# A change to a kernel

A Trainium2 kernel in raw Bass. Each change is traced through the code before it is run; then its result is given, and at the end why.

## The inputs

From the reference program:

~~~python
kernel_name = 'mk_adj_preln_d2_adj_r2_b6f35d'
~~~

The reference program's inputs, by name, type and shape:

~~~text
x: float32 [16, 512, 384]
adj: bool [16, 512, 512]
L0_gnn_W: float32 [12, 384, 32]
L0_gnn_b: float32 [32]
L0_gnn_w_src: float32 [12, 32, 1]
L0_gnn_w_dst: float32 [12, 32, 1]
L0_gnn_H_w: float32 [384, 384]
L0_gnn_H_b: float32 [384]
L1_gnn_Wq: float32 [384, 384]
L1_gnn_bq: float32 [384]
L1_gnn_Wk: float32 [384, 384]
L1_gnn_bk: float32 [384]
L1_gnn_Wv: float32 [384, 384]
L1_gnn_bv: float32 [384]
L1_gnn_Wf: float32 [384, 384]
L1_gnn_bf: float32 [384]
~~~

## The kernel

This version passes the check below. Parts that the changes do not touch are left out, as marked.

~~~python
from contextlib import ExitStack
import concourse.bass as bass
from concourse import mybir
F32, F32R, BF16, U8 = mybir.dt.float32, mybir.dt.float32r, mybir.dt.bfloat16, mybir.dt.uint8
ALU = mybir.AluOpType
ACT = mybir.ActivationFunctionType
AX_X = mybir.AxisListType.X
P = 128
NBATCH, N, D = 16, 512, 384
NT = N // P
KT = D // P
GH, GE = 12, 32
PAIRS = GH // 2
G_RING = 4
AH, AE = 6, 64
APAIRS = AH // 2
EPS = 1e-5
SLOPE = 0.2
NEG = -9.0e15
class Batch:
    def __init__(self, j, c):
        self.j, self.c = j, c
        self.parity = c % 2
    @property
    def index(self):
        return self.j * 2 + self.c
    def half(self):
        return self.j + self.c // 2
class Steps:
    def __init__(self, sem, per_batch):
        self.sem, self.per_batch = sem, per_batch
        self.credit = 2 * per_batch
    def done(self, batch, n):
        return batch.j * (2 * self.per_batch) + ((batch.c + 2) * self.per_batch + n)
# ... lines 35 to 38 left out
    def sem(self, batch):
        return self.sems[batch.parity]
    def done(self, batch):
        return batch.half() * (16 * self.count) + 32 * self.count
# ... lines 43 to 47 left out
        att, front, ahead = (Batch(0, c + i) if c + i < NBATCH else None for i in range(3))
# ... lines 49 to 52 left out
        att, front, pre = (Batch(0, c + i) if c + i < NBATCH else None for i in range(3))
        slot(att, front, Batch(0, c - 1) if c > 0 else None, pre)
RAW = D + GH + 1
FIRST, SECOND = Batch(0, 0), Batch(0, 1)
# ... lines 57 to 62 left out
LAST = NBATCH - 1
class LayerEnd:
    def __init__(self, nc, ctx):
        def sb(name, shape, dt=F32):
            return ctx.enter_context(nc.sbuf_tensor("a_" + name, shape, dt))
        def sem(name):
            return ctx.enter_context(nc.semaphore("a_" + name))
# ... lines 70 to 72 left out
        self.ident = sb("ident", [P, P])
# ... lines 74 to 77 left out
        self.gate = sb("gate", [P, NT, D])
        self.h0 = sb("h0", [P, NT, D])
# ... lines 80 to 93 left out
        self.w_hi = [self.at(f"a_w_hi{i}", [P, KT, D], F32R, i * weight) for i in range(4)]
        self.w_lo = [self.at(f"a_w_lo{i}", [P, KT, D], F32R, (4 + i) * weight) for i in range(4)]
        self.stage = [self.at(f"a_stage{i}", [P, KT, D], F32, (8 + i) * weight) for i in range(2)]
        part = 4 * APAIRS * N
# ... lines 98 to 114 left out
        self.weights_in, self.consts_in = [sem(f"weights_in{i}") for i in range(4)], sem("consts_in")
        self.const_hi, self.const_lo = sem("const_hi"), sem("const_lo")
        self.bias_made = sem("bias_made")
        self.alone_sp, self.alone_dve, self.alone_pool = sem("alone_sp"), sem("alone_dve"), sem("alone_pool")
# ... lines 119 to 122 left out
        self.x_in = Steps(sem("x_in"), 16)
# ... lines 124 to 126 left out
        self.gate_done = steps("gate_done", 1)
# ... lines 128 to 138 left out
        self.front_bank = [ctx.enter_context(nc.psum_tensor(f"a_ps_f{i}", [P, 512], F32)) for i in range(2)]
# ... lines 140 to 154 left out
    sp.dma_start(le.gate[:, :, :], parts["gate"][b.index, :, :, :]).then_inc(le.gate_in.sem, 16)
    sp.dma_start(le.h0[:, :, :], parts["h0"][b.index, :, :, :]).then_inc(le.h0_in.sem, 16)
# ... lines 157 to 216 left out
def norm_relu(act, le, f, tiles=range(NT)):
# ... lines 218 to 237 left out
def norm_stats(dve, le, f, tiles=range(NT)):
# ... lines 239 to 262 left out
        mm = pe.transpose(le.front_bank[k % 2][:, t * P:(t + 1) * P], le.h1[:, t, k * P:(k + 1) * P], le.ident[:, :])
# ... lines 264 to 271 left out
HALF = (slice(0, P // 2), slice(P // 2, P))
# ... lines 273 to 286 left out
        own, to = HALF[a], HALF[1 - a if i == 0 else a]
# ... lines 288 to 307 left out
    cols = slice(g * P, (g + 1) * P)
    for k in range(KT):
        for m, (lhs, rhs) in enumerate(((le.w_hi[i], le.hT_hi), (le.w_hi[i], le.hT_lo), (le.w_lo[i], le.hT_hi))):
# ... lines 311 to 329 left out
def graph_phase(nc, block, le, stored, x, adj, w, w_src, w_dst, h_w, h_b, parts, g_rows, x1,
                w_q, w_k, w_v, w_f, b_qkv, b_g):
    with ExitStack() as ctx:
        def sb(name, shape, dt=F32):
            return ctx.enter_context(nc.sbuf_tensor("g_" + name, shape, dt))
        def sem(name):
            return ctx.enter_context(nc.semaphore("g_" + name))
        def steps(name, per_batch):
            return Steps(sem(name), per_batch)
        ident, minus_half = le.ident, le.minus_half
        assert nc.sbuf_base == le.end
        hT_hi, hT_lo = sb("hT_hi", [P, KT, N], F32R), sb("hT_lo", [P, KT, N], F32R)
        w_hi, w_lo = sb("w_hi", [P, KT, D], F32R), sb("w_lo", [P, KT, D], F32R)
        hw_hi, hw_lo = sb("hw_hi", [P, KT, D], F32R), sb("hw_lo", [P, KT, D], F32R)
        tile = 4 * NT * D
        xin = [le.at(f"g_xin{i}", [P, NT, D], F32, i * tile) for i in range(2)]
        h0 = [le.at(f"g_h0_{i}", [P, NT, D], F32, (2 + i) * tile) for i in range(2)]
# ... lines 347 to 355 left out
        identb = sb("identb", [P, P], BF16)
        wsd = sb("wsd", [P, KT, P])
        ones_r = sb("ones_r", [P, P], F32R)
        hb_rows = sb("hb_rows", [P, D], F32R)
        hb32 = sb("hb32", [P, D])
# ... lines 361 to 368 left out
        gate = sb("gate", [P, NT, D])
# ... lines 370 to 373 left out
        g_all = sb("g_all", [P, 2 * G_RING, N])
        prob = sb("prob", [P, 8, N])
        flat_prob = prob[:, :, :].rearrange("p a n -> p (a n)")
        stage = flat_prob[:, 0:2 * KT * D].rearrange("p (i k n) -> p i k n", i=2, k=KT)
        oT = [sb(f"oT{i}", [P, N]) for i in range(2)]
        lone = [sb(f"lone{i}", [P, NT]) for i in range(2)]
        dn = sb("dn", [P, NT, GH])
        raw = [sb(f"raw{i}", [P, NT, RAW]) for i in range(2)]
# ... lines 382 to 388 stand in the diff
        alone_sp, alone_dve, alone_pool = sem("alone_sp"), sem("alone_dve"), sem("alone_pool")
        x_in = Transfers([sem("x_in0"), sem("x_in1")])
        adj_in = Transfers([sem("adj_in0"), sem("adj_in1")])
        h0_out, raw_out, gate_out, hmean_out = stored.h0_out, stored.raw_out, stored.gate_out, stored.hmean_out
        g_out = Steps(sem("g_out"), 16)
        g_in = [Steps(sem(f"g_in{pr}"), 16) for pr in range(PAIRS)]
# ... lines 395 to 412 left out
        z_ready = steps("z_ready", NT)
        gate_done = steps("gate_done", NT)
# ... lines 415 to 432 left out
        front_uses = (
# ... lines 434 to 439 left out
            + [(("z", t), (gate_done, t + 1)) for t in range(NT)]
# ... lines 441 to 443 left out
        place = {use[0]: n for n, use in enumerate(front_uses)}
        def bank(name, i=0):
            return ps_f[place[(name, i)] % 3]
        def wait_bank(pe, batch, name, i=0):
# ... lines 448 to 453 stand in the diff
        @block.sync
        def _(sp):
            for t in (x_in, adj_in, h0_out, raw_out):
                for s in t.sems:
                    sp.sem_inc(s, t.credit)
# ... lines 459 to 466 stand in the diff
                for src, at in ((w_src, 0), (w_dst, 32), (w_dst, 64)):
                    cols = flat[GE * r:GE * (r + 1), r + at:r + at + 2 * (P + 4) + 1:P + 4]
                    sp.dma_start(cols, src.rearrange("(q r) e o -> r e (q o)", r=4)[r, :, :],
                                 allow_slow_non_contiguous=True).then_inc(consts_in, 16)
            sp.dma_start(hb32[0:1, :], h_b.rearrange("(o n) -> o n", o=1)).then_inc(consts_in, 16)
            sp.dma_start(hb32[32:33, :], h_b.rearrange("(o n) -> o n", o=1)).then_inc(consts_in, 16)
            def load(batch):
                p = batch.parity
                sp.wait_ge(adj_cast.sem, adj_cast.done(batch, -NT))
# ... lines 476 to 481 stand in the diff
                             ).then_inc(x_in.sem(batch), 16)
            def store_h0(batch):
                sp.wait_ge(h0_done.sem, h0_done.done(batch, NT))
                sp.sem_inc(alone_sp, 1)
                sp.dma_start(parts["h0"][batch.index, :, :, :], h0[batch.parity][:, :, :]
                             ).then_inc(h0_out.sem(batch), 16)
            def store_gate(batch):
                sp.wait_ge(gate_done.sem, gate_done.done(batch, NT))
                sp.sem_inc(alone_sp, 1)
                sp.dma_start(parts["gate"][batch.index, :, :, :], gate[:, :, :]).then_inc(gate_out.sem, 16)
                sp.wait_ge(hm_done.sem, hm_done.done(batch, 1))
                sp.sem_inc(alone_sp, 1)
                sp.dma_start(parts["hmean"][batch.index, :, :], hmean[0:1, :]).then_inc(hmean_out.sem, 16)
            def store_raw(batch):
                sp.wait_ge(final_done.sem, final_done.done(batch, 2))
                sp.sem_inc(alone_sp, 1)
                sp.dma_start(parts["raw"][batch.index, :, :, :], raw[batch.parity][:, :, :]
                             ).then_inc(raw_out.sem(batch), 16)
            def store_g(batch):
                sp.wait_ge(grow_done.sem, grow_done.done(batch, 1))
                sp.sem_inc(alone_sp, 1)
                sp.dma_start(g_rows[batch.parity, :, :], g_row[0:GH, :]).then_inc(g_out.sem, 16)
                sp.wait_ge(g_out.sem, g_out.done(batch, 16))
                sp.sem_inc(alone_sp, 1)
            def spread_g(batch, pr):
                sp.wait_ge(prob_done.sem, prob_done.done(batch, 8 * (pr - G_RING + 1)))
                sp.sem_inc(alone_sp, 1)
# ... lines 509 to 574 left out
        def _(pool):
# ... lines 576 to 591 left out
            def slot(att, f, tail, ahead):
# ... lines 593 to 595 left out
                if at == 2:
                    pool.wait_ge(le.consts_in, 16 * 2)
                    pool.tensor_scalar(le.bias1[:, :], le.bias1[:, :], 1.0, None, ALU.add).then_inc(le.bias_made, 1)
# ... lines 599 to 616 left out
        def _(act):
            def load_consts():
                act.dma_start(le.b_cols[:, :, :], b_qkv[:, :, :]).then_inc(le.consts_in, 16)
                act.dma_start(le.bias1[:, :], b_g.rearrange("(o n) -> o n", o=1).broadcast_to([P, D])
                              ).then_inc(le.consts_in, 16)
            for s in (adj_cast, h0_done, hi_done, adjT_done, cshi_done, th_done, hs_done, gate_done,
                      hm_done, thT_done, qbrow_done, grow_done, qb_done, oT_done, raw_done):
                act.sem_inc(s.sem, s.credit)
# ... lines 625 to 635 stand in the diff
                act.wait_ge(adjT_ready.sem, adjT_ready.done(f, 0))
                act.wait_ge(lone_done.sem, lone_done.done(f, 0))
# ... lines 638 to 640 left out
            def front_norm(f):
# ... lines 642 to 644 left out
                for t in range(NT):
                    act.activation(h0[f.parity][:, t], xin[f.parity][:, t], ACT.Relu, bias=shift[:, t:t + 1],
                                   scale=rstd[:, t:t + 1]).then_inc(h0_done.sem, 1)
            def front_transposed(f):
                act.wait_ge(z_ready.sem, z_ready.done(f, 0))
# ... lines 650 to 656 left out
            def front_colsum(f):
                act.wait_ge(hi_done.sem, hi_done.done(f, KT))
                act.wait_ge(hm_ready.sem, hm_ready.done(f, 0))
                act.activation(cs_hi[:, :, :], colsum[:, :].unsqueeze(2).broadcast_to([P, KT, P]),
                               ACT.Identity, scale=1.0 / N).then_inc(cshi_done.sem, 1)
            def front_h(f, *tiles):
                act.wait_ge(thT_ready.sem, thT_ready.done(f, 0))
                act.wait_ge(h2_done.sem, h2_done.done(f, 0))
                for t in tiles:
                    act.wait_ge(h_ready.sem, h_ready.done(f, t + 1))
                    act.activation(th[:, t], bank("h", t)[:, 0:D], ACT.Tanh).then_inc(th_done.sem, 1)
                    act.activation(hs[:, t], bank("h", t)[:, 0:D], ACT.Copy).then_inc(hs_done.sem, 1)
            def front_thT(f):
                act.wait_ge(rows_ready.sem, rows_ready.done(f, 0))
                for k in range(KT):
                    act.wait_ge(thT_ready.sem, thT_ready.done(f, k + 1))
                    act.activation(thT[:, k], bank("thT", k)[:, :], ACT.Copy).then_inc(thT_done.sem, 1)
            def gates(f):
# ... lines 675 to 681 stand in the diff
                act.wait_ge(hm_ready.sem, hm_ready.done(f, 1))
                act.activation(hmean[:, :], bank("hm")[:, 0:D], ACT.Copy).then_inc(hm_done.sem, 1)
            def front_adjT(f):
                act.wait_ge(prob_done.sem, prob_done.done(f, -GH * NT))
                for t in range(NT):
                    act.wait_ge(adjT_ready.sem, adjT_ready.done(f, t + 1))
                    act.activation(adjT[f.parity][:, t], bank("adjT", t)[:, 0:N // 2].bitcast(BF16), ACT.Copy
                                   ).then_inc(adjT_done.sem, 1)
            def front_rows(f):
# ... lines 691 to 695 left out
                act.activation(g_row[0:GH, :], s_clip[0:GH, :], ACT.Exp, bias=ext[0:GH, 6:7],
                               scale=1.0 - SLOPE).then_inc(grow_done.sem, 1)
                act.wait_ge(qbT_ready.sem, qbT_ready.done(f, 0))
                act.activation(qb_rows[32:32 + GH, :], rows[32:32 + GH, :], ACT.Exp,
                               bias=ext[32:32 + GH, 2:3], scale=SLOPE - 1.0).then_inc(qbrow_done.sem, 1)
                act.activation(qb_rows[64:64 + GH, :], rows[64:64 + GH, :], ACT.Exp,
                               bias=ext[64:64 + GH, 3:4]).then_inc(qbrow_done.sem, 1)
            def front_qb(f):
# ... lines 704 to 707 left out
                act.activation(qb[f.parity][:, :, :], turned[:, :, 32:76], ACT.Copy).then_inc(qb_done.sem, 1)
# ... lines 709 to 719 left out
            def lead(at, pr):
# ... lines 721 to 734 left out
                if at == LAST and pr in (2, 3):
                    first_qk_hi(act, le, pr - 2)
                if (at, pr) == (LAST, 4):
                    double_keys(act, le, FIRST, 0)
                if at == LAST and pr >= 4:
# ... lines 740 to 745 stand in the diff
                    if tail is not None and pr == 0:
                        turned(tail, PAIRS - 1)
                    if att is not None and pr == 0:
                        mean(att)
# ... lines 750 to 755 stand in the diff
                        act.wait_ge(prob_used.sem, prob_used.done(att, 8 * (pr + 1)))
                        act.wait_ge(out_ready.sem, out_ready.done(att, pr - 1))
                        act.activation(oT[pr % 2][:, :], ps_o[pr % 2][:, :], ACT.Copy
                                       ).then_inc(oT_done.sem, 1)
# ... lines 760 to 765 stand in the diff
        def _(pe):
            for s in (le.hT_ready, le.qk_ready, hT_ready, adjT_ready, h_ready, z_ready, hm_ready, thT_ready, rows_ready, qbT_ready,
# ... lines 768 to 776 stand in the diff
                    terms += [(a_hi, b_hi), (a_hi, b_lo), (a_lo, b_hi)]
                if bias is not None:
                    terms.append(bias)
                for n, (lhs, rhs) in enumerate(terms):
                    mm = pe.matmul(out, lhs, rhs, start=n == 0, stop=n == len(terms) - 1)
                return mm
            def front_transpose(f):
                for k in range(KT):
                    wait_bank(pe, f, "hT", k)
                    for t in range(NT):
                        pe.wait_ge(h0_done.sem, h0_done.done(f, t + 1))
                        mm = pe.transpose(bank("hT", k)[:, t * P:(t + 1) * P],
                                          h0[f.parity][:, t, k * P:(k + 1) * P], ident[:, :])
                    mm.then_inc(hT_ready.sem, 1)
# ... lines 791 to 796 stand in the diff
                        mm = pe.transpose(out[:, t * P:(t + 1) * P], adjb[:, t, m * P:(m + 1) * P],
                                          identb[:, :])
                    mm.then_inc(adjT_ready.sem, 1)
# ... lines 800 to 817 stand in the diff
                wait_bank(pe, f, "hm")
                split_product(bank("hm")[:, 0:D], [(cs_hi[:, k], cs_lo[:, k], w_hi[:, k], w_lo[:, k])
                                                   for k in range(KT)]).then_inc(hm_ready.sem, 1)
            def front_thT(f):
                for k in range(KT):
                    wait_bank(pe, f, "thT", k)
                    for t in range(NT):
                        pe.wait_ge(th_done.sem, th_done.done(f, t + 1))
                        mm = pe.transpose(bank("thT", k)[:, t * P:(t + 1) * P], th[:, t, k * P:(k + 1) * P],
                                          ident[:, :])
                    mm.then_inc(thT_ready.sem, 1)
# ... lines 829 to 834 stand in the diff
            def front_qbT(f):
                wait_bank(pe, f, "qbT")
                pe.wait_ge(qbrow_done.sem, qbrow_done.done(f, 2))
                for t in range(NT):
                    mm = pe.transpose(bank("qbT")[:, t * P:(t + 1) * P], qb_rows[:, t * P:(t + 1) * P],
                                      ident[:, :])
                mm.then_inc(qbT_ready.sem, 1)
# ... lines 842 to 844 left out
            def turn(b, pr):
                pe.wait_ge(oT_done.sem, oT_done.done(b, pr + 1))
                pe.wait_ge(raw_done.sem, raw_done.done(b, 2 * pr))
                for t in range(NT):
                    mm = pe.transpose(ps_t[:, t], oT[pr % 2][:, t * P:(t + 1) * P], ident[:, :])
                mm.then_inc(out_ready.sem, 1)
            def lead(pr):
# ... lines 852 to 854 left out
                if pr in (2, 3):
# ... lines 856 to 862 stand in the diff
                    mean(att)
                for pr in range(PAIRS):
# ... lines 865 to 870 stand in the diff
                                h = 2 * pr + a
                                n = 8 * pr + 2 * m + a
                                pe.wait_ge(prob_done.sem, prob_done.done(att, n + 1))
                                pe.matmul(ps_o[pr % 2][64 * a:64 * a + GE + 1, :],
                                          h2[att.parity][:, m, h], prob[:, n % 8],
                                          start=m == 0, stop=m == NT - 1).then_inc(prob_used.sem, 1)
                    if att is not None and pr > 0:
                        turn(att, pr - 1)
# ... lines 879 to 884 stand in the diff
        @block.vector
        def _(dve):
# ... lines 887 to 891 left out
            dve.memset(qb_rows[:, :], 0.0).then_inc(const_lo, 1)
# ... lines 893 to 908 stand in the diff
                for t in range(NT):
                    dve.bn_stats(stats[:, t], xin[p][:, t]).then_inc(stat_done.sem, 1)
# ... lines 911 to 917 left out
                dve.tensor_scalar(mv[:, :, 1], mv[:, :, 1], EPS, None, ALU.add).then_inc(var_eps.sem, 1)
# ... lines 919 to 923 left out
            def front_transposed(f):
                dve.wait_ge(z_ready.sem, z_ready.done(f, 0))
# ... lines 926 to 998 left out
            def lead(at, pr):
# ... lines 1000 to 1013 left out
                if (at, pr) == (LAST, 5):
                    weight_lo(dve, le, 2)
                    weight_lo(dve, le, 3)
            def slot(att, f, tail, ahead):
                at = None if att is None else att.index
                for pr in range(PAIRS):
                    for part in range(4):
# ... lines 1021 to 1026 stand in the diff
                            probabilities(att, pr, part)
                        if part == 2 and pr == 1 and tail is not None:
# ... lines 1029 to 1031 left out
def dense_phase(nc, block, le, stored, x, parts, x1, rdn_rows, adj, b_f, out):
    with ExitStack() as ctx:
        def sb(name, shape, dt=F32):
            return ctx.enter_context(nc.sbuf_tensor("a_" + name, shape, dt))
        def sem(name):
            return ctx.enter_context(nc.semaphore("a_" + name))
        def steps(name, per_batch):
            return Steps(sem(name), per_batch)
        ident, w_hi, w_lo, b_cols = le.ident, le.w_hi, le.w_lo, le.b_cols
# ... lines 1041 to 1050 left out
        rdn_all = [sb(f"rdn_all{i}", [P, N]) for i in range(2)]
        context = sb("context", [P, N])
        bf_all = sb("bf_all", [P, D])
        res = sb("res", [P, NT, D])
        c_hi = [sb(f"c_hi{i}", [P, APAIRS, N], F32R) for i in range(2)]
        c_lo = [sb(f"c_lo{i}", [P, APAIRS, N], F32R) for i in range(2)]
        def psum(name, dims=(512,)):
            return ctx.enter_context(nc.psum_tensor("a_" + name, [P, *dims], F32))
        ps_s = [psum(f"ps_s{i}") for i in range(2)]
        ps_p = [psum(f"ps_p{i}") for i in range(2)]
        ps_o = psum("ps_o")
        ps_m = psum("ps_m")
        ps_f = le.front_bank
        bf_in, rdn_clear = sem("bf_in"), sem("rdn_clear")
        alone_sp, alone_dve, alone_pool = le.alone_sp, le.alone_dve, le.alone_pool
        hT_ready, h1_done = le.hT_ready, le.h1_done
        mask_done = le.mask_done
# ... lines 1068 to 1073 stand in the diff
        score_ready = steps("score_ready", AH * NT)
        max_done = steps("max_done", AH * NT)
        exp_done = steps("exp_done", AH * NT)
        probT_ready = steps("probT_ready", AH * NT)
        probT_act = steps("probT_act", APAIRS * NT)
        probT_dve = steps("probT_dve", APAIRS * NT)
        av_done = steps("av_done", APAIRS * 2 * NT)
        rdn_done = steps("rdn_done", APAIRS)
# ... lines 1082 to 1088 stand in the diff
        f_ready = steps("f_ready", NT)
        res_done = steps("res_done", NT)
        front_uses = (
            [(("hT", k), (hi_done, k + 1), (lo_done, k + 1)) for k in range(KT)]
            + [(("qk", n), (qk_hi, 2 * n + 2), (qk_lo, 2 * n + 2)) for n in range(2 * (APAIRS - 1))]
            + [(("v", t), (v_done, t + 1)) for t in range(NT)]
            + [(("qk", n), (qk_hi, 2 * n + 2), (qk_lo, 2 * n + 2)) for n in range(2 * (APAIRS - 1), 2 * APAIRS)]
        )
        place = {use[0]: n for n, use in enumerate(front_uses)}
        def bank(name, i):
            return ps_f[place[(name, i)] % 2]
        def wait_bank(pe, batch, name, i):
            n = place[(name, i)]
            last = n - 2 if n >= 2 else max(m for m in range(len(front_uses)) if m % 2 == n)
# ... lines 1103 to 1108 stand in the diff
        TRANSPOSE_AT = {6: (0, 1), 7: (2,)}
        PROJECT_AT = {6: 0, 7: 1, 10: 2, 11: 3}
# ... lines 1111 to 1120 left out
        END = Batch(0, NBATCH - 1)
# ... lines 1122 to 1131 left out
        def prob_slot(b, g, t, a):
            return 8 * ((b.parity + g) % 2) + 2 * t + a
# ... lines 1134 to 1136 left out
        def _(sp):
            for s in (res_in, out_stored, rdn_out, *rdn_in):
                sp.sem_inc(s.sem, s.credit)
# ... lines 1140 to 1170 stand in the diff
            def make_mask(f):
                pool.wait_ge(le.adj_in.sem, le.adj_in.done(f, 16))
                pool.wait_ge(max_done.sem, max_done.done(f, -AH * NT))
# ... lines 1174 to 1179 stand in the diff
                    gather(pool, le, pre, 1)
                if f is not None:
                    norm_rstd(pool, le, f)
                if pre is not None:
# ... lines 1184 to 1193 stand in the diff
                    for t in range(NT):
                        blend(pool, le, pre, t)
                    add_guest(pool, le, pre)
            make_mask(FIRST)
            add_guest(pool, le, SECOND)
            pool.wait_ge(stored.raw_out.sem(END), stored.raw_out.done(END))
# ... lines 1200 to 1202 left out
        def _(act):
            for s in (v_done, exp_done, probT_act, chi_done):
                act.sem_inc(s.sem, s.credit)
            def front_transposed(f, k):
# ... lines 1207 to 1209 left out
                act.activation(hT_hi[:, k], bank("hT", k)[:, :], ACT.Identity).then_inc(hi_done.sem, 1)
# ... lines 1211 to 1215 left out
            def values(f, t):
                act.wait_ge(av_done.sem, av_done.done(f, -2 * E))
                act.wait_ge(v_ready.sem, v_ready.done(f, t + 1))
                act.activation(v[f.parity][:, t], bank("v", t)[:, 0:D], ACT.Copy).then_inc(v_done.sem, 1)
            def store_rdn(b, g):
                act.wait_ge(turned_done.sem, turned_done.done(b, g + 1))
                act.sem_inc(alone_act, 1)
                for i in range(NT):
                    act.dma_start(rdn_rows[g, :, 32 * i:32 * (i + 1)], rdnT[32 * i:32 * i + 2 * NT, :]
                                  ).then_inc(rdn_out.sem, 16)
            def spread_rdn(b, g):
                act.wait_ge(ctx_done.sem, ctx_done.done(b, (0, -1, 1)[g]))
# ... lines 1228 to 1236 stand in the diff
                act.activation(c_hi[b.parity][:, g], context[:, :], ACT.Identity, bias=b_cols[:, 2, g:g + 1]
                               ).then_inc(chi_done.sem, 1)
            def exponentials(b, e, a):
# ... lines 1240 to 1242 left out
                act.wait_ge(max_done.sem, max_done.done(b, 2 * e + a + 1))
                act.wait_ge(rdn_done.sem, rdn_done.done(b, g - APAIRS + 1))
                act.activation(tile, tile, ACT.Exp, bias=neg_max[:, h, t:t + 1],
                               scale=-1.0, accum_out=den[:, h, t:t + 1]).then_inc(exp_done.sem, 1)
# ... lines 1247 to 1291 left out
        def _(pe):
            for s in (v_ready, score_ready, probT_ready, av_done, f_ready):
                pe.sem_inc(s.sem, s.credit)
            def split_product(out, pairs):
                terms = []
                for a_hi, a_lo, b_hi, b_lo in pairs:
                    terms += [(a_hi, b_hi), (a_hi, b_lo), (a_lo, b_hi)]
                for n, (lhs, rhs) in enumerate(terms):
                    mm = pe.matmul(out, lhs, rhs, start=n == 0, stop=n == len(terms) - 1)
                return mm
            def front_transpose(f, k):
                wait_bank(pe, f, "hT", k)
                for t in range(NT):
                    pe.wait_ge(h1_done.sem, h1_done.done(f, t + 1))
                    mm = pe.transpose(bank("hT", k)[:, t * P:(t + 1) * P],
                                      h1[:, t, k * P:(k + 1) * P], ident[:, :])
                mm.then_inc(hT_ready.sem, 1)
            def front_qk(f, n):
# ... lines 1310 to 1314 left out
                cols = slice(g * P, (g + 1) * P)
# ... lines 1316 to 1318 left out
            def values(f, t):
# ... lines 1320 to 1322 left out
                cols = slice(t * P, (t + 1) * P)
# ... lines 1324 to 1326 left out
            def scores(b, e):
# ... lines 1328 to 1332 left out
                cols = slice(t * P, (t + 1) * P)
                at = score_slot(b, g)
                for a in range(2):
                    pe.wait_ge(max_done.sem, max_done.done(b, 2 * e + a - 1))
# ... lines 1337 to 1340 left out
            def turn_prob(b, n):
# ... lines 1342 to 1344 left out
                for a, evacuated in enumerate((probT_act, probT_dve)):
                    pe.wait_ge(evacuated.sem, evacuated.done(b, n))
                    for t in range(NT):
                        mm = pe.transpose(ps_p[a][:, t * P:(t + 1) * P],
                                          prob[:, prob_slot(b, g, t, a), m * P:(m + 1) * P], ident[:, :])
                    mm.then_inc(probT_ready.sem, 1)
            def attend(b, n):
# ... lines 1352 to 1355 left out
                for a, evacuated in enumerate((probT_act, probT_dve)):
                    h = 2 * g + a
                    pe.wait_ge(evacuated.sem, evacuated.done(b, n + 1))
# ... lines 1359 to 1364 stand in the diff
                pe.wait_ge(res_done.sem, res_done.done(b, t))
                cols = slice(t * P, (t + 1) * P)
                c = b.parity
                split_product(ps_m[:, 0:D], [(c_hi[c][:, k, cols], c_lo[c][:, k, cols], w_hi[3][:, k], w_lo[3][:, k])
                                             for k in range(KT)]).then_inc(f_ready.sem, 1)
            def slot(att, f, tail, pre):
                for e in range(E):
# ... lines 1372 to 1375 left out
                        turn_prob(*entry)
# ... lines 1377 to 1384 stand in the diff
                        for n in OWN_QK_AT.get(e, ()):
# ... lines 1386 to 1391 left out
            pe.wait_ge(stored.raw_done.sem, stored.raw_done.done(END, 2 * PAIRS))
# ... lines 1393 to 1395 left out
        def _(dve):
# ... lines 1397 to 1406 left out
            def row_max(b, e, a):
# ... lines 1408 to 1414 left out
                dve.tensor_tensor_reduce(out=prob[:, prob_slot(b, g, t, a)], in0=ps_s[a][:, :],
                                         in1=mask[b.parity][:, t],
                                         scale=-1.0 / AE ** 0.5, scalar=3.0e38, op0=ALU.add, op1=ALU.min,
                                         accum_out=neg_max[:, h, t:t + 1]).then_inc(max_done.sem, 1)
# ... lines 1419 to 1422 left out
            def invert(b, g):
# ... lines 1424 to 1427 left out
                dve.wait_ge(rdn_done.sem, rdn_done.done(b, g + 1))
# ... lines 1429 to 1435 stand in the diff
                dve.tensor_tensor(context[:, :], ps_o[:, :], rdn_all[g % 2][:, :], ALU.mult).then_inc(ctx_done.sem, 1)
            def context_lo(b, g):
                dve.wait_ge(chi_done.sem, chi_done.done(b, g + 1))
                dve.wait_ge(ctx_done.sem, ctx_done.done(b, g + 1))
                dve.wait_ge(f_ready.sem, f_ready.done(b, -NT))
                dve.scalar_tensor_tensor(out=c_lo[b.parity][:, g], in0=context[:, :], scalar=b_cols[:, 2, g:g + 1],
                                         in1=c_hi[b.parity][:, g], op0=ALU.add, op1=ALU.subtract
                                         ).then_inc(clo_done.sem, 1)
# ... lines 1444 to 1450 stand in the diff
                        front_qk(att, n)
# ... lines 1452 to 1484 left out
def build(nc, x, adj, g_w, g_b, g_w_src, g_w_dst, g_h_w, g_h_b,
# ... lines 1486 to 1494 left out
    x1 = scratch("x1_scratch", [NBATCH, N, D])
    rdn_rows = scratch("rdn_rows_scratch", [APAIRS, 2 * NT, P])
    g_rows = scratch("g_rows_scratch", [2, GH, N])
    with ExitStack() as ctx:
        def sem(name):
            return ctx.enter_context(nc.semaphore("g_" + name))
        def steps(name, per_batch):
            return Steps(sem(name), per_batch)
        le, stored = LayerEnd(nc, ctx), Parts(sem, steps)
# ... lines 1504 to 1530 left out
~~~

## The check

Each version is built for the chip and then run in the instruction-level simulator with its race detector on. The run must end, and the outputs must be finite and agree with the reference within bounds. A version can fail by a data race, a semaphore race, a deadlock, NaN or inf, wrong values, a read of memory that it has not written, or a refusal by the build. The simulator fills memory that was never written with NaN and refuses most reads of bytes that still belong to an earlier tile.

## Change 1, to the kernel above

~~~diff
--- before.py
+++ after.py
@@ -382,7 +382,7 @@
         ps_o = [ctx.enter_context(nc.psum_tensor(f"g_ps_o{i}", [P, 512], F32)) for i in range(2)]
         ps_t = ctx.enter_context(nc.psum_tensor("g_ps_t", [P, NT, P], F32))
         ps_f = [ctx.enter_context(nc.psum_tensor(f"g_ps_f{i}", [P, 512], F32)) for i in range(3)]
-        weights_in, consts_in = sem("weights_in"), sem("consts_in")
+        w_in, hw_in, consts_in = sem("w_in"), sem("hw_in"), sem("consts_in")
         const_made = sem("const_made")
         const_hi = sem("const_hi")
         const_lo = sem("const_lo")
@@ -448,6 +448,8 @@
             n = place[(name, i)] - 3
             for done, count in front_uses[n % len(front_uses)][1:]:
                 pe.wait_ge(done.sem, done.done(batch, count if n >= 0 else count - done.per_batch))
+        def gate_bank(batch, t):
+            return ps_o[1] if (batch.index, t) == (0, 1) else bank("z", t)
         G_AHEAD = 2
         def g_slot(b, pr):
             return 2 * ((b.parity * PAIRS + pr) % G_RING)
@@ -459,8 +461,10 @@
             for s in (gate_out, hmean_out, g_out, *g_in, le.raw_in, le.gate_in, le.h0_in, le.x_in, le.hmean_in,
                       le.x1_out, le.adj_in, *le.twice_in):
                 sp.sem_inc(s.sem, s.credit)
-            sp.dma_start(stage[:, 0], w.rearrange("(k p) n -> p k n", p=P)).then_inc(weights_in, 16)
-            sp.dma_start(stage[:, 1], h_w.rearrange("(k p) n -> p k n", p=P)).then_inc(weights_in, 16)
+            sp.dma_start(xin[0][:, :, :], x[0, :, :].rearrange("(t p) d -> p t d", p=P)
+                         ).then_inc(x_in.sem(FIRST), 16)
+            sp.dma_start(stage[:, 0], w.rearrange("(k p) n -> p k n", p=P)).then_inc(w_in, 16)
+            sp.dma_start(stage[:, 1], h_w.rearrange("(k p) n -> p k n", p=P)).then_inc(hw_in, 16)
             sp.wait_ge(const_made, 3)
             flat = wsd[:, :, :].rearrange("p q c -> p (q c)")
             for r in range(4):
@@ -476,6 +480,8 @@
                 sp.sem_inc(alone_sp, 1)
                 sp.dma_start(adj8[p][:, :, :], adj[batch.index, :, :].rearrange("(t p) m -> p t m", p=P)
                              ).then_inc(adj_in.sem(batch), 16)
+                if batch.index == 0:
+                    return
                 sp.wait_ge(h0_done.sem, h0_done.done(batch, -NT))
                 sp.sem_inc(alone_sp, 1)
                 sp.dma_start(xin[p][:, :, :], x[batch.index, :, :].rearrange("(t p) d -> p t d", p=P)
@@ -625,11 +631,14 @@
             for s in (le.h1_done, le.share_done, le.ex_done, le.hi_done, le.qk_hi):
                 act.sem_inc(s.sem, s.credit)
             load_consts()
-            act.wait_ge(weights_in, 32)
-            act.activation(w_hi[:, :, :], stage[:, 0], ACT.Identity).then_inc(const_hi, 1)
-            act.activation(hw_hi[:, :, :], stage[:, 1], ACT.Identity).then_inc(const_hi, 1)
-            act.wait_ge(const_made, 5)
-            act.activation(identb[:, :], ident[:, :], ACT.Identity).then_inc(const_hi, 1)
+            def weights():
+                act.wait_ge(w_in, 16)
+                act.activation(w_hi[:, :, :], stage[:, 0], ACT.Identity).then_inc(const_hi, 1)
+            def gate_weights():
+                act.wait_ge(hw_in, 16)
+                act.activation(hw_hi[:, :, :], stage[:, 1], ACT.Identity).then_inc(const_hi, 1)
+                act.wait_ge(const_made, 5)
+                act.activation(identb[:, :], ident[:, :], ACT.Identity).then_inc(const_hi, 1)
             def front_cast(f):
                 p = f.parity
                 act.wait_ge(adj_in.sem(f), adj_in.done(f))
@@ -675,7 +684,7 @@
                 act.wait_ge(gate_out.sem, gate_out.done(f, 0))
                 for t in range(NT):
                     act.wait_ge(z_ready.sem, z_ready.done(f, t + 1))
-                    act.activation(gate[:, t], bank("z", t)[:, 0:D], ACT.Tanh, scale=0.5
+                    act.activation(gate[:, t], gate_bank(f, t)[:, 0:D], ACT.Tanh, scale=0.5
                                    ).then_inc(gate_done.sem, 1)
             def mean(f):
                 act.wait_ge(hmean_out.sem, hmean_out.done(f, 0))
@@ -740,6 +749,7 @@
                     weight_hi(act, le, pr - 2)
             def slot(att, f, tail, ahead):
                 at = None if att is None else att.index
+                lead_front = f if att is None and f is not None else Batch(-1, 0)
                 for pr in range(PAIRS):
                     if att is not None and pr == 0:
                         gates(att)
@@ -750,6 +760,8 @@
                     if f is not None:
                         for step, *args in front_before[pr]:
                             step(f, *args)
+                    if (f, pr) == (lead_front, 0):
+                        weights()
                     if att is not None and pr > 0:
                         turned(att, pr - 1)
                     if att is not None:
@@ -760,6 +772,8 @@
                     if f is not None:
                         for step, *args in front_after[pr]:
                             step(f, *args)
+                    if (f, pr) == (lead_front, 0):
+                        gate_weights()
                     lead(at, pr)
             graph_slots(slot)
         @block.tensor
@@ -768,9 +782,6 @@
                       prob_used, out_ready):
                 pe.sem_inc(s.sem, s.credit)
             pe.wait_ge(const_made, 5)
-            pe.wait_ge(const_hi, 3)
-            pe.wait_ge(const_lo, 6)
-            pe.wait_ge(consts_in, 16 * 14)
             def split_product(out, pairs, bias=None):
                 terms = []
                 for a_hi, a_lo, b_hi, b_lo in pairs:
@@ -791,6 +802,8 @@
             def front_adjT(f):
                 for m in range(NT):
                     wait_bank(pe, f, "adjT", m)
+                    if f.index == 0:
+                        pe.wait_ge(const_hi, 3)
                     out = bank("adjT", m)[:, 0:N // 2].bitcast(BF16)
                     pe.wait_ge(adj_cast.sem, adj_cast.done(f, NT))
                     for t in range(NT):
@@ -800,18 +813,22 @@
             def front_linear(f, name, tiles, r_hi, r_lo, ready):
                 pe.wait_ge(hi_done.sem, hi_done.done(f, KT))
                 pe.wait_ge(lo_done.sem, lo_done.done(f, KT))
+                if f.index == 0:
+                    pe.wait_ge(const_lo, 5 if name == "h" else 8)
                 for t in tiles:
-                    wait_bank(pe, f, name, t)
+                    out = gate_bank(f, t) if name == "z" else bank(name, t)
+                    if out is not ps_o[1]:
+                        wait_bank(pe, f, name, t)
                     cols = slice(t * P, (t + 1) * P)
-                    split_product(bank(name, t)[:, 0:D],
+                    split_product(out[:, 0:D],
                                   [(hT_hi[:, k, cols], hT_lo[:, k, cols], r_hi[:, k], r_lo[:, k])
                                    for k in range(KT)],
                                   bias=(ones_r[:, :], hb_rows[:, :]) if name == "z" else None,
                                   ).then_inc(ready.sem, 1)
             def front_h(f, *tiles):
                 front_linear(f, "h", tiles, w_hi, w_lo, h_ready)
-            def gates(f):
-                front_linear(f, "z", range(NT), hw_hi, hw_lo, z_ready)
+            def gates(f, *tiles):
+                front_linear(f, "z", tiles, hw_hi, hw_lo, z_ready)
             def mean(f):
                 pe.wait_ge(cshi_done.sem, cshi_done.done(f, 1))
                 pe.wait_ge(cslo_done.sem, cslo_done.done(f, 1))
@@ -829,6 +846,8 @@
             def front_rows(f):
                 wait_bank(pe, f, "rows")
                 pe.wait_ge(thT_done.sem, thT_done.done(f, KT))
+                if f.index == 0:
+                    pe.wait_ge(consts_in, 16 * 14)
                 for k in range(KT):
                     mm = pe.matmul(bank("rows")[:, :], wsd[:, k], thT[:, k], start=k == 0, stop=k == KT - 1)
                 mm.then_inc(rows_ready.sem, 1)
@@ -856,7 +875,7 @@
                     first_qk(pe, le, pr - 2)
             def slot(att, f, tail, ahead):
                 if att is not None:
-                    gates(att)
+                    gates(att, *(range(2, NT) if att.index == 0 else range(NT)))
                 if tail is not None:
                     turn(tail, PAIRS - 1)
                 if att is not None:
@@ -865,6 +884,8 @@
                     if att is not None:
                         if pr == 0:
                             pe.wait_ge(h2_done.sem, h2_done.done(att, 2))
+                        if (att.index, pr) == (0, 1):
+                            pe.wait_ge(gate_done.sem, gate_done.done(att, 2))
                         pe.wait_ge(oT_done.sem, oT_done.done(att, pr - 1))
                         for m in range(NT):
                             for a in range(2):
@@ -879,6 +900,8 @@
                     if f is not None:
                         for step, *args in front_before[pr] + front_after[pr]:
                             step(f, *args)
+                    if att is None and f is not None and pr == 4:
+                        gates(f, 0, 1)
                     if att is not None and att.index == LAST:
                         lead(pr)
             graph_slots(slot)
@@ -893,16 +916,19 @@
             dve.memset(ps_o[0][:, :], 0.0).then_inc(const_lo, 1)
             dve.memset(ps_o[1][:, :], 0.0).then_inc(const_lo, 1)
             dve.memset(ones_r[:, :].bitcast(F32), 1.0).then_inc(const_lo, 1)
-            dve.wait_ge(const_hi, 3)
-            dve.tensor_tensor(w_lo[:, :, :], stage[:, 0], w_hi[:, :, :], ALU.subtract).then_inc(const_lo, 1)
-            dve.tensor_tensor(hw_lo[:, :, :], stage[:, 1], hw_hi[:, :, :], ALU.subtract).then_inc(const_lo, 1)
-            dve.wait_ge(const_made, 3)
-            dve.wait_ge(consts_in, 16 * 14)
-            dve.tensor_copy(hb_rows[:, :], hb32[:, :]).then_inc(const_lo, 1)
-            dve.wait_ge(const_lo, 7)
-            dve.tensor_tensor(hb_rows[32:33, :], hb32[32:33, :], hb_rows[32:33, :], ALU.subtract
-                              ).then_inc(const_lo, 1)
-            dve.wait_ge(const_lo, 8)
+            def weights():
+                dve.wait_ge(const_hi, 1)
+                dve.tensor_tensor(w_lo[:, :, :], stage[:, 0], w_hi[:, :, :], ALU.subtract).then_inc(const_lo, 1)
+            def gate_weights():
+                dve.wait_ge(const_hi, 2)
+                dve.tensor_tensor(hw_lo[:, :, :], stage[:, 1], hw_hi[:, :, :], ALU.subtract).then_inc(const_lo, 1)
+                dve.wait_ge(const_made, 3)
+                dve.wait_ge(consts_in, 16 * 14)
+                dve.tensor_copy(hb_rows[:, :], hb32[:, :]).then_inc(const_lo, 1)
+                dve.wait_ge(const_lo, 7)
+                dve.tensor_tensor(hb_rows[32:33, :], hb32[32:33, :], hb_rows[32:33, :], ALU.subtract
+                                  ).then_inc(const_lo, 1)
+                dve.wait_ge(const_lo, 8)
             def front_norm(f):
                 p = f.parity
                 dve.wait_ge(x_in.sem(f), x_in.done(f))
@@ -1021,6 +1047,10 @@
                         if f is not None:
                             for step in front[pr][part]:
                                 step(f)
+                        if (att, pr, part) == (None, 0, 3) and f is not None:
+                            weights()
+                        if (att, pr, part) == (None, 1, 2) and f is not None:
+                            gate_weights()
                         if (pr, part) == (0, 0) and att is not None:
                             front_h2(att)
                         if part < 2 and att is not None:
@@ -1068,6 +1098,7 @@
         res_in = Steps(sem("res_in"), 16)
         res_biased = steps("res_biased", 1)
         out_stored = Steps(sem("out_stored"), 16)
+        last_stored = sem("last_stored")
         hi_done, lo_done, qk_ready, qk_hi, qk_lo = le.hi_done, le.lo_done, le.qk_ready, le.qk_hi, le.qk_lo
         v_ready = steps("v_ready", NT)
         v_done = steps("v_done", NT)
@@ -1082,7 +1113,7 @@
         turned_done = steps("turned_done", APAIRS)
         alone_act = le.alone_act
         rdn_out = Steps(sem("rdn_out"), 64 * APAIRS)
-        rdn_in = [Steps(sem(f"rdn_in{g}"), 16) for g in range(APAIRS)]
+        rdn_in = [Steps(sem(f"rdn_in{g}"), 32) for g in range(APAIRS)]
         ctx_done = steps("ctx_done", APAIRS)
         chi_done = steps("chi_done", APAIRS)
         clo_done = steps("clo_done", APAIRS)
@@ -1103,6 +1134,11 @@
             for done, count in front_uses[last][1:]:
                 pe.wait_ge(done.sem, done.done(batch, count if n >= 2 else count - done.per_batch))
         E = APAIRS * NT
+        def sums(b):
+            return le.h0 if b.index == LAST else res
+        last_banks = [ps_s[0], ps_s[1], ps_f[0], ps_f[1]]
+        def out_bank(b, t):
+            return last_banks[t] if b.index == LAST else ps_m
         V_AT = {2: (0, 1), 3: (2, 3)}
         OWN_QK_AT = {0: (2,), 1: (3,), 4: (4,), 5: (5,)}
         NEXT_QK_AT = {8: (0,), 9: (1,)}
@@ -1140,31 +1176,41 @@
             sp.dma_start(bf_all[:, :], b_f.rearrange("(o n) -> o n", o=1).broadcast_to([P, D])).then_inc(bf_in, 16)
             store_x1(sp, le, x1, SECOND)
             def load_residual(b):
-                sp.wait_ge(out_stored.sem, out_stored.done(b, 0))
-                sp.sem_inc(alone_sp, 1)
+                if b.index < LAST:
+                    sp.wait_ge(out_stored.sem, out_stored.done(b, 0))
+                    sp.sem_inc(alone_sp, 1)
                 sp.wait_ge(le.x1_out.sem, le.x1_out.done(b, 16))
                 sp.sem_inc(alone_sp, 1)
-                sp.dma_start(res[:, :, :], x1[b.index, :, :].rearrange("(t p) d -> p t d", p=P)
+                sp.dma_start(sums(b)[:, :, :], x1[b.index, :, :].rearrange("(t p) d -> p t d", p=P)
                              ).then_inc(res_in.sem, 16)
             def store(b):
                 sp.wait_ge(res_done.sem, res_done.done(b, NT))
                 sp.sem_inc(alone_sp, 1)
                 sp.dma_start(out[b.index, :, :].rearrange("(t p) d -> p t d", p=P), res[:, :, :]
                              ).then_inc(out_stored.sem, 16)
+            def store_last(b):
+                for t in range(NT):
+                    sp.wait_ge(res_done.sem, res_done.done(b, t + 1))
+                    sp.sem_inc(alone_sp, 1)
+                    sp.dma_start(out[b.index, t * P:(t + 1) * P, :], sums(b)[:, t]).then_inc(last_stored, 16)
             def slot(att, f, tail, pre):
                 if pre is not None:
                     load_parts(sp, le, parts, pre)
                 if f is not None:
                     load_adj(sp, le, adj, f)
-                if tail is not None:
+                if tail is not None and tail.index < LAST:
                     load_residual(tail)
+                if att is not None and att.index == LAST:
+                    load_residual(att)
                 if pre is not None:
                     load_x(sp, le, x, pre)
                     store_x1(sp, le, x1, pre)
-                if tail is not None:
+                if tail is not None and tail.index < LAST:
                     store(tail)
             dense_slots(slot)
-            sp.wait_ge(out_stored.sem, out_stored.done(Batch(0, NBATCH - 1), 16))
+            store_last(END)
+            sp.wait_ge(out_stored.sem, out_stored.done(Batch(0, NBATCH - 2), 16))
+            sp.wait_ge(last_stored, 16 * NT)
         @block.gpsimd
         def _(pool):
             pool.sem_inc(res_biased.sem, res_biased.credit)
@@ -1174,6 +1220,11 @@
                 pool.sem_inc(alone_pool, 1)
                 pool.tensor_scalar(mask[f.parity][:, :, :], le.adj8[:, :, :], -NEG, NEG, ALU.mult, ALU.add
                                    ).then_inc(mask_done.sem, 1)
+            def add_bias(b):
+                pool.wait_ge(res_in.sem, res_in.done(b, 16))
+                pool.tensor_tensor(sums(b)[:, :, :], sums(b)[:, :, :],
+                                   bf_all[:, :].unsqueeze(1).broadcast_to([P, NT, D]), ALU.add
+                                   ).then_inc(res_biased.sem, 1)
             def slot(att, f, tail, pre):
                 if pre is not None:
                     gather(pool, le, pre, 0)
@@ -1184,10 +1235,10 @@
                     gather(pool, le, pre, 2)
                     gather(pool, le, pre, 3)
                     half_gate(pool, le, pre)
-                if tail is not None:
-                    pool.wait_ge(res_in.sem, res_in.done(tail, 16))
-                    pool.tensor_tensor(res[:, :, :], res[:, :, :], bf_all[:, :].unsqueeze(1).broadcast_to([P, NT, D]),
-                                       ALU.add).then_inc(res_biased.sem, 1)
+                if tail is not None and tail.index < LAST:
+                    add_bias(tail)
+                if att is not None and att.index == LAST:
+                    add_bias(att)
                 if f is not None:
                     make_mask(f)
                 if pre is not None:
@@ -1228,9 +1279,10 @@
                 act.sem_inc(alone_act, 1)
                 act.wait_ge(rdn_out.sem, rdn_out.done(b, 64 * (g + 1)))
                 act.sem_inc(alone_act, 1)
-                act.dma_start(rdn_all[g % 2][:, :],
-                              rdn_rows[g, :, :].rearrange("(a o t) n -> a o (t n)", a=2, o=1).broadcast_to([2, AE, N])
-                              ).then_inc(rdn_in[g].sem, 16)
+                for a in range(2):
+                    act.dma_start(rdn_all[g % 2][HALF[a], :],
+                                  rdn_rows[g, NT * a:NT * (a + 1), :].rearrange("(o t) n -> o (t n)", o=1)
+                                  .broadcast_to([AE, N])).then_inc(rdn_in[g].sem, 16)
             def context_hi(b, g):
                 act.wait_ge(ctx_done.sem, ctx_done.done(b, g + 1))
                 act.wait_ge(f_ready.sem, f_ready.done(b, -NT))
@@ -1359,6 +1411,25 @@
                     pe.matmul(ps_o[64 * a:64 * a + AE, :], v[b.parity][:, m, AE * h:AE * (h + 1)],
                               probT[:, 2 * (n % 2) + a], start=m == 0, stop=m == NT - 1
                               ).then_inc(av_done.sem, 1)
+            def project_pairs(b, t, pairs):
+                pe.wait_ge(chi_done.sem, chi_done.done(b, pairs[-1] + 1))
+                pe.wait_ge(clo_done.sem, clo_done.done(b, pairs[-1] + 1))
+                cols = slice(t * P, (t + 1) * P)
+                c = b.parity
+                for k in pairs:
+                    for m, (lhs, rhs) in enumerate(((c_hi[c][:, k, cols], w_hi[3][:, k]),
+                                                    (c_hi[c][:, k, cols], w_lo[3][:, k]),
+                                                    (c_lo[c][:, k, cols], w_hi[3][:, k]))):
+                        mm = pe.matmul(out_bank(b, t)[:, 0:D], lhs, rhs, start=k == 0 and m == 0,
+                                       stop=k == APAIRS - 1 and m == 2)
+                if pairs[-1] == APAIRS - 1:
+                    mm.then_inc(f_ready.sem, 1)
+            def project_last(b):
+                pe.wait_ge(max_done.sem, max_done.done(b, AH * NT))
+                for t in range(NT):
+                    project_pairs(b, t, range(APAIRS - 1))
+                for t in range(NT):
+                    project_pairs(b, t, range(APAIRS - 1, APAIRS))
             def project(b, t):
                 pe.wait_ge(chi_done.sem, chi_done.done(b, APAIRS))
                 pe.wait_ge(clo_done.sem, clo_done.done(b, APAIRS))
@@ -1377,8 +1448,10 @@
                     entry = entry_at(att, tail, e, NT + 1)
                     if entry is not None:
                         attend(*entry)
-                    if tail is not None and e in PROJECT_AT:
+                    if tail is not None and att is not None and e in PROJECT_AT:
                         project(tail, PROJECT_AT[e])
+                    if att is None and e == NT:
+                        project_last(tail)
                     if att is not None:
                         for t in V_AT.get(e, ()):
                             values(att, t)
@@ -1429,7 +1502,7 @@
                 dve.wait_ge(rdn_out.sem, rdn_out.done(b, 64 * g))
                 dve.transpose(rdnT[:, :], rdn[:, :]).then_inc(turned_done.sem, 1)
             def scale_context(b, g):
-                dve.wait_ge(rdn_in[g].sem, rdn_in[g].done(b, 16))
+                dve.wait_ge(rdn_in[g].sem, rdn_in[g].done(b, 32))
                 dve.wait_ge(chi_done.sem, chi_done.done(b, g))
                 dve.wait_ge(clo_done.sem, clo_done.done(b, g))
                 dve.wait_ge(av_done.sem, av_done.done(b, 8 * (g + 1)))
@@ -1444,7 +1517,7 @@
             def residual(b, t):
                 dve.wait_ge(f_ready.sem, f_ready.done(b, t + 1))
                 dve.wait_ge(res_biased.sem, res_biased.done(b, 1))
-                dve.tensor_tensor(res[:, t], ps_m[:, 0:D], res[:, t], ALU.add).then_inc(res_done.sem, 1)
+                dve.tensor_tensor(sums(b)[:, t], out_bank(b, t)[:, 0:D], sums(b)[:, t], ALU.add).then_inc(res_done.sem, 1)
             def fronts(att, f, e):
                 if att is not None:
                     for n in OWN_QK_AT.get(e, ()):
~~~

### Trace

1. Hunks in order.
- Semaphores: `weights_in` becomes `w_in` and `hw_in`.
- `gate_bank`: batch 0, tile 1 of z goes to `ps_o[1]`.
- SP prologue: batch 0's `xin[0]` is loaded first; the two weight loads take separate semaphores.
- `load`: batch 0 returns after adjacency.
- ACT: casts become `weights()` and `gate_weights()`, called in the lead slot at pr 0; `gates` reads `gate_bank`.
- PE: three prologue waits move to `front_adjT`, `front_linear` and `front_rows`; z tiles 0 and 1 of batch 0 move to the lead slot, pr 4; a `gate_done` wait stands at (0, 1).
- DVE: the `w_lo`, `hw_lo` and `hb_rows` work moves into the lead slot.
- Dense: `last_stored`; `rdn_in` counts 32 through two DMAs; `sums`, `out_bank`, `store_last`, `add_bias`, `project_pairs` and `project_last`; batch 15's residual moves to `le.h0` and is loaded one slot earlier.

2. Does `const_lo` still count right? `qb_rows`, two `ps_o` memsets and `ones_r` give 4; `w_lo` gives 5, `hw_lo` 6, the `hb_rows` copy 7, the row subtraction 8. All are DVE increments. For h, `5 if name == "h"` covers `w_lo`, and `w_hi` through DVE's `const_hi` wait. For z, 8 covers `hw_lo` and both bias rows. `const_hi` is 1 for `w_hi`, 2 for `hw_hi`, 3 for `identb`, all ACT. The counts agree. `consts_in` has 4·3 + 2 = 14 DMAs, waited for in total before `wsd` is read.

3. Can the moved constants form a cycle? ACT's `weights()` follows `front_before[0]`, and `gate_weights()` follows `front_after[0]`. PE's `front_adjT` needs `const_hi` 3. A cycle would need ACT to wait on adjT within pr 0. The step tables are left out, so none is shown. `(f, pr) == (lead_front, 0)` holds by identity in the slot with no `att`; elsewhere `lead_front` is a fresh Batch. DVE's `(att, pr, part) == (None, 0, 3)` is likewise limited to that slot.

4. Is the early `xin[0]` load safe? `sp.sem_inc(s, t.credit)` for `x_in` comes before it on SP, and it increments `x_in.sem(FIRST)`, as the old load did. `load` returns before a second copy for batch 0. Nothing printed uses that buffer earlier. Closed.

5. Does `ps_o[1]` hold z tile 1 safely? The DVE memset is covered by PE's `const_lo` 8 wait. ACT reads after `z_ready.done(f, 2)`. The first attention write to `ps_o[1]` is pr 1, behind `gate_done.done(att, 2)`. ACT's `gates` stands at pr 0 of that slot, and PE's tiles 2 and 3 come earlier, so the wait can end. Partitions 33..63 and 97..127 then hold finite z values instead of zeros; the attention head rows are rewritten with `start=m == 0`, each half in its own quadrants. `[P, 512]` takes 384 columns. Closed.

6. Does skipping z1 in the bank rotation break a later user? The use three places after z1 takes z1's old bank and waits only for `gate_done` 2, while that bank's real previous tenant is three places before z1. Most of `front_uses` is left out. If that tenant is `rows`, PE's `front_qbT` waits for `qbrow_done` 2, behind ACT's reads. No failure follows from the printed lines.

7. Do the two `rdn_all` DMAs match the old one? For a = 0 and 1, rows 4a..4a+3 of `rdn_rows[g]` flatten to [1, 512] and broadcast to 64 partitions, `HALF[a]`. That is the former layout. Both DMAs increment `rdn_in[g]`, and the only printed wait is for the full 32; the credit follows `per_batch`. Two in flight with a wait for the total are safe. `last_stored` is the same: four DMAs, one wait for 64.

8. Do the last projection's banks clash? `project_last` waits `max_done.done(b, AH * NT)`, so all score reads of `ps_s` are over. `ps_f` was evacuated through q, k and v before those scores could run. Each output tile has its own bank with one start (`k == 0 and m == 0`). At e = 4 of the tail slot it stands after `attend`, so the last pair's `chi_done` and `clo_done` can come. `f_ready` is incremented once per tile. Closed.

9. Is `le.h0` free when batch 15's residual lands? The load waits `le.x1_out.done(b, 16)`, so batch 15's x1 has been stored, after the blend that it rests on. SP also passed `store` of batch 13, behind `res_done` of batch 13, whose projections at e = 6..11 follow the transposes of batch 15 at e = 6 and 7 on PE. The buffer is free.

10. What does `res_in` see in the slot with att = 15 and tail = 14? `pre` and `f` are None. SP runs `load_residual(tail)`:
`sp.wait_ge(out_stored.sem, out_stored.done(b, 0))`, then the `x1_out` wait for 14, then a DMA into `res` with `.then_inc(res_in.sem, 16)`. Next, in the same slot, `if att is not None and att.index == LAST: load_residual(att)`. For 15, the `if b.index < LAST:` guard removes the `out_stored` wait; what remains is `le.x1_out.done(15, 16)`, from a store issued two slots earlier, when 15 was `pre`. Then a DMA into `le.h0` increments the same `res_in.sem` by 16.

11. Does anything hold the second DMA until the first has landed? Numbers: `res_in` has per_batch 16 and credit 32. `done(14, 16)` = 16·16 + 16 = 272, and `done(15, 16)` = 288. Before the slot, batches 0..13 leave 32 + 224 = 256. Both DMAs then add 16 from 256. SP waits on nothing that follows from the first: no `res_in` wait, no `res_biased` wait, and `out_stored.done(15, 0)` is skipped. `sp.sem_inc(alone_sp, 1)` is only an increment.

12. Pool's `add_bias(tail)` waits `res_in.done(14, 16)` = 272. With both in flight, that value can be met by a mixture, such as 8 engines of each. The Trainium skill's page on DMA states that completion is not FIFO per issuing engine and that two in-flight DMAs sharing a semaphore let the earlier wait pass too soon. Sharing the SP queue therefore gives no order. Pool would then read and write `res` while x1 of batch 14 is still landing.

13. Was this so before? Formerly each `load_residual(b)` waited for the previous batch's output store, which follows `res_done`, `res_biased` and the `res_in` wait, so only one increment was outstanding. The removed guard and the load's old place on SP, behind `store` of the previous batch, were what separated the increments. Elsewhere the kernel separates such pairs: `x_in` and `adj_in` have a semaphore per parity, and this diff splits `w_in` from `hw_in`. The suspicion stands.

14. Weighing. The slot-table questions rest on unseen lines and show no failure. The certain finding is `res_in`: the wait for 272 can be met by increments of either residual load. The values may come out right on a simulated schedule, yet the wait is ambiguous by construction. The forecast is a semaphore race at batch 14's residual, with the resulting data race on `res` as its consequence.

Verdict before the run: it fails with a semaphore race (chance of passing: 17 in 100).

### Result

The version failed with a semaphore race.

~~~text
SemaphoreRace: Pool (I-12672) waits for semaphore $209 a_res_in >= 272, which can be met by SP (I-11758) (incremented it to 272) and also by SP (I-11761) (incremented it to 288): on hardware the wait may pass after either.
~~~

## Trying a fix

Steps 10 to 12 found it: SP issues batch 14's residual DMA, which brings `a_res_in` to 272, and batch 15's, which brings it to 288, with nothing between them. Pool's wait for 272 belongs to `add_bias(tail)`. A repair can order the second increment after the first DMA has landed.

~~~diff
--- before.py
+++ after.py
@@ -1180,4 +1180,7 @@
                     sp.wait_ge(out_stored.sem, out_stored.done(b, 0))
                     sp.sem_inc(alone_sp, 1)
+                else:
+                    sp.wait_ge(res_in.sem, res_in.done(b, 0))
+                    sp.sem_inc(alone_sp, 1)
                 sp.wait_ge(le.x1_out.sem, le.x1_out.done(b, 16))
                 sp.sem_inc(alone_sp, 1)
~~~

For batch 15, `res_in.done(b, 0)` is 272, so SP issues the DMA into `le.h0` only after batch 14's residual has landed. The increment to 288 then follows everything that Pool's 272 counts. The first DMA needs nothing from the second, so no cycle arises, and the early load and all counts stay. A later fault in the last projection or in the reuse of `le.h0` could still show, though the printed waits cover both. Chance of passing: 85 in 100.

The patched version passed the check.

The run confirms that the patched version passes in the simulator; it was not run on a chip. The patch cures the fault and gives up only the overlap of the two residual loads. "With nothing between them" is false: an `x1_out` wait and an `alone_sp` increment stand there, but neither waits for batch 14's load. "All counts stay" misses `alone_sp`, which the patch increments once more; no printed line waits on it. "The printed waits cover both" guessed at left-out lines for the `ps_f` banks and the readers of `le.h0`.

## Why change 1 failed

The rule: a wait for a count is safe from a further increment when that increment is ordered after the wait or after the increments it counts. The Trainium skill on DMA adds that a wait can pass on a later DMA's engine completions when two in flight share a semaphore.

Before the change, `out_stored.done(b, 0)` held each load until the previous batch's output was stored, which followed its bias add. The change issues batch 15's load one slot earlier, ahead of batch 14's `store`, and skips that wait for it, so a chip could add the bias to `res` before batch 14 has fully landed (not run).

The trace in hindsight. Steps 10 to 12 decided it.
Step 3 is false in "A cycle would need ACT to wait on adjT within pr 0": waiting in `front_before[0]`, ahead of `weights()`, on an h product, which needs `const_lo` 5 and so `const_hi` 1 from `weights()`, would also close one.
Step 9 is false in saying that batch 13's projections at e = 6..11 follow the transposes at e = 6 and 7: the projection at e = 6 comes before anything at e = 7. The one at e = 11, which the store also needs, comes after.
Steps 3 and 6 rested on left-out step tables and bank uses, step 8 on the left-out waits in `scores` and on `entry_at`, and part of 9 on the unseen PE order and readers of `le.h0`. The patched version passes with those parts unchanged, which settles them for the simulator, not for a chip.

To carry over. When a change moves an increment or drops a wait that kept two increments of one semaphore apart, take each wait on that semaphore and check that every increment it does not count is ordered after the wait or after the increments it counts.
